# A change to a kernel

A Trainium2 kernel in raw Bass. Each change is traced through the code before it is run; then its result is given, and at the end why.

## The inputs

From the reference program:

~~~python
kernel_name = 'mk_seq_preln_d2_jaxref_r4_515e0a'
~~~

The reference program's inputs, by name, type and shape:

~~~text
L0_attn_x: float32 [4, 1024, 256]
L0_attn_W_in: float32 [256, 1024]
L0_attn_W_A: float32 [512, 16]
L0_attn_W_B: float32 [512, 16]
L0_attn_W_C: float32 [512, 16]
L0_attn_W_out: float32 [512, 256]
L0_attn_norm_w: float32 [512]
L0_ffn_gate_w: float32 [8, 256]
L0_ffn_gate_b: float32 [8]
L0_ffn_w1: float32 [8, 256, 512]
L0_ffn_b1: float32 [8, 512]
L0_ffn_w2: float32 [8, 512, 256]
L0_ffn_b2: float32 [8, 256]
L1_attn_W_qkv: float32 [768, 256]
L1_attn_W_o: float32 [256, 256]
L1_ffn_Wr: float32 [256, 16]
L1_ffn_Wg: float32 [16, 256, 128]
L1_ffn_Wu: float32 [16, 256, 128]
L1_ffn_Wd: float32 [16, 128, 256]
L1_ffn_Sg: float32 [256, 256]
L1_ffn_Su: float32 [256, 256]
L1_ffn_Sd: float32 [256, 256]
~~~

## The kernel

This version passes the check below. Parts that the changes do not touch are left out, as marked.

~~~python
import concourse.bass as bass
from concourse import mybir
from contextlib import ExitStack
FP32 = mybir.dt.float32
FP32R = mybir.dt.float32r
BF16 = mybir.dt.bfloat16
U32 = mybir.dt.uint32
ALU = mybir.AluOpType
ACT = mybir.ActivationFunctionType
AXX = mybir.AxisListType.X
P = 128
H = P // 2
BATCH, SEQ, DM = 4, 1024, 256
TOK = BATCH * SEQ
NT = TOK // P
TPB = SEQ // P
KD = DM // P
# ... lines 18 to 32 left out
    def wait(self):
        self.eng.wait_ge(self.sem, self.base + self.k)
# ... lines 35 to 42 left out
def wait(eng, sem, value):
    if not isinstance(value, int) or value > 0:
        eng.wait_ge(sem, value)
# ... lines 46 to 65 left out
def constants(nc, sb, early, sem):
    c = {}
    c["ident"] = ident = sb("ident", [P, P])
# ... lines 69 to 81 left out
    with nc.Block() as block:
        @block.gpsimd
        def _(pool):
            fills = ((ident, 0.0), (neg_tri, -1.0), (neg_suf, -1.0), (neg_one, -1.0), (one, 1.0),
# ... lines 86 to 89 left out
            nc.gpsimd.affine_select(out=ident[:], in_=ident[:], compare_op=ALU.not_equal, fill=1.0, base=0,
# ... lines 91 to 110 left out
G = 2
NG = NT // G
def front(nc, sb, pb, sem, c, x_in, w_in_dram, w_abc_dram, w_out_dram, norm_w_dram, x1_dram, w_gate_dram, gate_b_dram,
          gathered, kept, E, fetch):
    ident, mhalf, one, neg_one, causal4 = c["ident"], c["mhalf"], c["one"], c["neg_one"], c["causal4"]
# ... lines 116 to 126 left out
    w_gate = sb("w_gate", [P, KD, E])
# ... lines 128 to 133 left out
    xn = sb("xn", [P, B4, DM])
    xnt = sb("xnt", [P, 2, KD, P])
# ... lines 136 to 166 left out
    logits = sb("logits", [P, B4, E])
# ... lines 168 to 175 left out
    both = sb("both", [P, B4 + 1, E], BF16)
# ... lines 177 to 183 left out
    earlier = sb("earlier", [P, P], BF16)
# ... lines 185 to 197 left out
    ps_h = [pb(f"ps_h{h}", [P, DI]) for h in range(2)]
    ps_y = pb("ps_y", [P, KI, P])
    ps_o = pb("ps_o", [P, DM + 1])
    ps_ta = pb("ps_ta", [P, 4, P])
    ps_tb = pb("ps_tb", [P, 4, P])
    ps_s = pb("ps_s", [P, B4, P])
    ps_m = pb("ps_m", [P, DI])
    ps_cum = ps_m[:, 0:5 * S4 + 1]
    ps_abc = ps_m[:, 336:336 + 3 * NS]
    ps_logits = ps_m[:, 384:384 + B4 * E].rearrange("p (b e) -> p b e", e=E)
    ps_rank = ps_m[:, 416:416 + (B4 + 1) * E]
    ps_list = ps_s[:, 0:2, :]
# ... lines 210 to 223 left out
    (r_ln_steps, r_var_ready, r_rstd_ready, r_xn_ready, rt_done, r_xnt_ready, logits_done, logits_taken, sort_steps, soft_steps,
     shifted_ready, exp_ready, top_steps, both_ready, rank_done, row_ready, place_steps, pos_ready, kept_ready, list_steps,
     entry_ready, list_done, list_ready, padded) = (sem("p_" + n) for n in (
        "r_ln_steps", "r_var_ready", "r_rstd_ready", "r_xn_ready", "rt_done", "r_xnt_ready", "logits_done", "logits_taken",
# ... lines 228 to 238 left out
    def live(ch):
        return 0 <= ch < C
    with nc.Block() as block:
        @block.sync
        def _(sp):
# ... lines 244 to 255 left out
            sp.dma_start(w_gate[:], w_gate_dram.rearrange("(k p) n -> p k n", p=P)).then_inc(w_gate_loaded, 16)
# ... lines 257 to 266 left out
            for e0 in range(0, E, 4):
                rows = nc.values_load_multi_w_load_instructions(
                    pad_row[0:1, e0:e0 + 4], engines=[sp.engine], min_val=0, max_val=(E - 1) * CAP + TOK,
                    skip_runtime_bounds_check_because="a row is a region's start and a count of at most all tokens")[1]
# ... lines 271 to 276 left out
        def _(pool):
# ... lines 278 to 283 left out
            def gate(k, b):
                n = B4 * k + b
                pool.wait_ge(gated_ready, n + 1)
                pool.wait_ge(sig_ready, 2 * n + 2)
                nc.gpsimd.tensor_tensor(xi[:, k % 2, b, :], xi[:, k % 2, b, :], sig_z[:, n % 2, :],
                                        ALU.mult).then_inc(xi_ready, 1)
# ... lines 290 to 314 left out
            for k in range(C + 3):
                q, r, u = k - 1, k - 2, k - 3
                if live(k):
                    gate(k, 0)
                if live(r):
                    rsqrt_x1(r)
                if live(k):
                    gate(k, 1)
                    gate(k, 2)
# ... lines 324 to 329 left out
                if live(k):
                    gate(k, 3)
# ... lines 332 to 346 left out
        def _(dve):
# ... lines 348 to 363 left out
            def normalise_x(k, b):
# ... lines 365 to 367 left out
                nc.vector.tensor_scalar(xn[:, b, :], x_t[:, k % 3, b, :], mean_var[:, b, 0:1], rstd[:, b:b + 1],
                                        ALU.subtract, ALU.mult).then_inc(xn_ready, 1)
            def gate(k, b):
                n = B4 * k + b
                dve.wait_ge(sig_ready, 2 * n + 1)
                wait(dve, st_done, k - 1)
                nc.vector.tensor_tensor(xi[:, k % 2, b, :], ps_h[0][:], sig_a[:, n % 2, :], ALU.mult).then_inc(gated_ready, 1)
# ... lines 375 to 431 left out
            def sort(r):
                sort_chain.at(r)
                dve.wait_ge(logits_done, r + 1)
                nc.vector.tensor_tensor(logits[:], ps_logits, gate_b[:].unsqueeze(1).broadcast_to([P, B4, E]),
                                        ALU.add).then_inc(logits_taken, 1)
                dve.wait_ge(logits_taken, r + 1)
                for b in range(B4):
                    sort_chain.step(nc.vector.max(best[:, b, :], logits[:, b, :]))
# ... lines 440 to 443 left out
            def choose(r):
                top_chain.at(r)
                for b in range(B4):
                    top_chain.step(nc.vector.max_index(best_at[:, b, :], best[:, b, :], logits[:, b, :]))
# ... lines 448 to 485 left out
            for k in range(C + 3):
# ... lines 487 to 493 left out
                if live(k):
                    gate(k, 0)
                if live(u):
                    choose(u)
                if live(k):
                    gate(k, 1)
# ... lines 500 to 504 left out
                if live(k):
                    gate(k, 2)
# ... lines 507 to 520 left out
                if live(k):
                    gate(k, 3)
# ... lines 523 to 567 left out
            nc.vector.tensor_copy(tile_list[:], ps_list[0:1, :, 0:n_list]).then_inc(list_ready, 1)
# ... lines 569 to 571 left out
        def _(act):
            def copy_x(k, b):
# ... lines 574 to 576 left out
                nc.scalar.activation(xnt[:, n % 2], ps_ta[:, 0:KD, :], ACT.Copy).then_inc(xnt_ready, 1)
# ... lines 578 to 587 left out
            def copy_xi(k, b):
# ... lines 589 to 591 left out
                nc.scalar.activation(xit[:, n % 2], ps_ta[:], ACT.Copy).then_inc(xit_ready, 1)
            def copy_abc(k, b):
# ... lines 594 to 596 left out
                nc.scalar.activation(abc[:, k % 2, b, :], ps_abc, ACT.Copy).then_inc(abc_ready, 1)
# ... lines 598 to 614 left out
            def copy_bxt(q):
                act.wait_ge(bxt_done, q + 1)
                wait(act, s_done, q)
                nc.scalar.activation(bxt[:], ps_tb[:, 0, :], ACT.Copy).then_inc(bxt_ready, 1)
            def copy_c0(q):
                act.wait_ge(c0_done, q + 1)
                nc.scalar.activation(c0t[:], ps_tb[:], ACT.Copy).then_inc(c0_ready, 1)
            def copy_c1(q):
                act.wait_ge(c1_done, q + 1)
                nc.scalar.activation(c1t[:], ps_tb[:, :, H:P], ACT.Copy).then_inc(c1_ready, 1)
            def copy_cp(q):
                act.wait_ge(cp_done, q + 1)
                wait(act, y_done, B4 * q)
                nc.scalar.activation(cpt[:], ps_tb[:], ACT.Copy).then_inc(cp_ready, 1)
            def take(q, b):
# ... lines 630 to 632 left out
                nc.scalar.activation(ys[:, n % 2], ps_y[:], ACT.Copy).then_inc(ys_ready, 1)
# ... lines 634 to 636 left out
            def copy_x1(r, kd):
                act.wait_ge(rt_done, 2 * r + kd + 1)
                wait(act, logits_done, r)
                nc.scalar.activation(r_xnt[:, kd], ps_tb[:], ACT.Copy).then_inc(r_xnt_ready, 1)
# ... lines 641 to 704 left out
        def _(pe):
            def turn_x(k, b):
# ... lines 707 to 714 left out
                for j in range(KD):
                    last = nc.tensor.transpose(ps_ta[:, j, :], xn[:, b, j * P:(j + 1) * P], ident[:])
                last.then_inc(tx_done, 1)
            def go_in(k, b, h):
# ... lines 719 to 724 left out
                for j in range(KD):
                    last = nc.tensor.matmul(ps_h[h][:], xnt[:, n % 2, j, :], w_in[:, j, h * DI:(h + 1) * DI],
                                            start=(j == 0), stop=(j == KD - 1))
                last.then_inc(xz_done, 1)
            def turn_xi(k, b):
# ... lines 730 to 735 left out
                for j in range(KI):
                    last = nc.tensor.transpose(ps_ta[:, j, :], xi[:, k % 2, b, j * P:(j + 1) * P], ident[:])
# ... lines 738 to 750 left out
            def cumulate(q):
                pe.wait_ge(ea_ready, q + 1)
                wait(pe, logits_taken, q - 1)
# ... lines 754 to 757 left out
            def turn_bx(q):
# ... lines 759 to 763 left out
                nc.tensor.transpose(ps_tb[:, 0, :], bx[:].rearrange("p b n -> p (b n)"), ident[:]).then_inc(bxt_done, 1)
            def turn_c0(q):
                pe.wait_ge(bx_ready, 5 * q + 2)
                pe.wait_ge(bxt_ready, q + 1)
                for b in range(B4):
                    last = nc.tensor.transpose(ps_tb[:, b, :], masked(diag["c0"], b), ident[:])
                last.then_inc(c0_done, 1)
            def turn_c1(q):
                pe.wait_ge(bx_ready, 5 * q + 3)
                pe.wait_ge(c0_ready, q + 1)
                for b in range(B4):
                    last = nc.tensor.transpose(ps_tb[:, b, :], masked(diag["c1"], b), ident[:])
# ... lines 776 to 781 left out
            def turn_cp(q):
                pe.wait_ge(bx_ready, 5 * q + 4)
                for b in range(B4):
                    last = nc.tensor.transpose(ps_tb[:, b, :], masked(diag["p"], b), ident[:])
# ... lines 786 to 811 left out
            def turn_x1(r, kd):
# ... lines 813 to 818 left out
                for b in range(B4):
                    if kd == 0:
                        pe.wait_ge(r_xn_ready, B4 * r + b + 1)
                    last = nc.tensor.transpose(ps_tb[:, b, :], r_xn[:, r % 2, b, kd * P:(kd + 1) * P], ident[:])
                last.then_inc(rt_done, 1)
            def weigh(r, half):
                if half == 0:
# ... lines 826 to 830 left out
                    else:
                        pe.wait_ge(logits_taken, r)
# ... lines 833 to 836 left out
                for b in range(half * 2, half * 2 + 2):
                    for kd in range(KD):
                        last = nc.tensor.matmul(ps_logits[:, b, :], r_xnt[:, kd, b, :], w_gate[:, kd, :],
# ... lines 840 to 842 left out
            def rank(u):
                pe.wait_ge(both_ready, u + 1)
                if live(u + 3):
                    pe.wait_ge(abc_ready, B4 * (u + 3) + 2)
                elif u + 3 > C:
                    pe.wait_ge(logits_taken, u + 1)
                tiles = both[:].rearrange("p b e -> p (b e)")
                nc.tensor.matmul(ps_rank, earlier[:], tiles, start=True, stop=False)
                for j in range(1, B4 + 1):
                    last = nc.tensor.matmul(ps_rank[:, j * E:], all_ones[:], tiles[:, 0:(B4 + 1 - j) * E], start=False, stop=(j == B4))
                last.then_inc(rank_done, 1)
            pe.wait_ge(w_in_loaded, 16)
            turn_x(0, 0)
            for k in range(C + 3):
# ... lines 857 to 906 left out
                if live(u):
                    rank(u)
# ... lines 909 to 933 left out
            for i in range(2):
                last = nc.tensor.matmul(ps_list[0:1, i, :], entry[:, i:i + 1], ident[:], start=True, stop=True)
            last.then_inc(list_done, 1)
RING = 6
def run_experts(nc, sb, pb, sem, c, name, E, gathered, outputs, kept, up, down, weights, late, by_row=False):
    ident = c["ident"]
# ... lines 940 to 943 left out
    relu = b_up is not None
# ... lines 945 to 956 left out
    ps_x = pb(name + "ps_x", [P, KD, P])
    ps_h = [pb(f"{name}ps_h{s}", [P, width]) for s in range(2)]
    ps_ht = [pb(f"{name}ps_ht{s}", [P, blocks, P]) for s in range(2)]
    ps_y = [pb(f"{name}ps_y{s}", [P, DM]) for s in range(2)]
    x_loaded = [sem(f"{name}x_loaded{s}") for s in range(RING)]
    stored = [sem(f"{name}stored{s}") for s in range(RING)]
    xt_done, xt_ready, h_done, sig_ready, gated, h_ready, ht_done, ht_ready, y_done, y_ready = (sem(name + n) for n in (
        "xt_done", "xt_ready", "h_done", "sig_ready", "gated", "h_ready", "ht_done", "ht_ready", "y_done", "y_ready"))
    def entries(eng, t, what, top):
        n = min(4, n_list - t)
        return nc.values_load_multi_w_load_instructions(
            tiles[0:1, what, t:t + n], engines=[eng.engine], min_val=0, max_val=top,
            skip_runtime_bounds_check_because="every entry of the list is a minimum with this bound, or made from one")[1]
    def live(t):
        return 0 <= t < n_list
    with nc.Block() as block:
# ... lines 973 to 999 left out
        def _(pe):
# ... lines 1001 to 1003 left out
            def turn_x(t):
                pe.wait_ge(x_loaded[t % RING], 16 * (t // RING) + 16)
                wait(pe, xt_ready, t)
                for j in range(KD):
                    last = nc.tensor.transpose(ps_x[:, j, :], x_t[:, t % RING, j * P:(j + 1) * P], ident[:])
                last.then_inc(xt_done, 1)
            def go_up(t):
                pe.wait_ge(xt_ready, t + 1)
                wait(pe, h_ready, t - 1)
                for j in range(KD):
                    last = nc.tensor.matmul(ps_h[t % 2][:], xt[:, t % 2, j, :], w_up[:, j, bass.ts(expert[t], width)],
                                            start=(j == 0), stop=(j == KD - 1))
                last.then_inc(h_done, 1)
            def turn_h(t):
                pe.wait_ge(h_ready, t + 1)
                wait(pe, ht_ready, t - 1)
                for j in range(blocks):
                    last = nc.tensor.transpose(ps_ht[t % 2][:, j, :], h[:, t % 2, j * P:(j + 1) * P], ident[:])
# ... lines 1022 to 1031 left out
            for i in range(n_list + 3):
                if live(i):
                    turn_x(i)
                if live(i - 1):
                    go_up(i - 1)
# ... lines 1037 to 1043 left out
        def _(dve):
# ... lines 1045 to 1057 left out
            def finish(t):
                dve.wait_ge(y_done, t + 1)
                wait(dve, stored[t % RING], 16 * (t // RING))
                if b_down is not None:
# ... lines 1062 to 1079 left out
        def _(act):
            def copy_x(t):
                act.wait_ge(xt_done, t + 1)
                wait(act, h_done, t - 1)
                nc.scalar.activation(xt[:, t % 2], ps_x[:], ACT.Copy).then_inc(xt_ready, 1)
# ... lines 1085 to 1088 left out
            def copy_h(t):
                act.wait_ge(ht_done, t + 1)
                wait(act, y_done, t - 1)
                nc.scalar.activation(ht[:, t % 2], ps_ht[t % 2][:], ACT.Relu if relu else ACT.Copy).then_inc(ht_ready, 1)
# ... lines 1093 to 1107 left out
def project_qkv(nc, sb, pb, sem, c, x_dram, outputs, kept, sum_dram, w_qkv_dram, rope_dram, qkt_dram, v_dram, fetch):
    ident, mhalf = c["ident"], c["mhalf"]
    J = 4
    TG = J * P
# ... lines 1112 to 1129 left out
    xn = sb("d_xn", [P, J, DM])
    xnt = sb("d_xnt", [P, KD, TG])
# ... lines 1132 to 1136 left out
    ps_xnt = pb("d_ps_xnt", [P, KD, TG])
    ps_v = pb("d_ps_v", [P, J, DM])
    ps_qk = [pb(f"d_ps_qk{i}", [P, TG]) for i in range(NB)]
# ... lines 1140 to 1156 left out
    def live(g):
        return 0 <= g < groups
    with nc.Block() as block:
# ... lines 1160 to 1287 left out
        def _(act):
            act.wait_ge(w_loaded, 16)
            for n in range(NB):
                which, odd = n // 2, n % 2
                nc.scalar.activation(w_qk[:, :, n, :], w[:, :, which * DM + odd:(which + 1) * DM:2], ACT.Copy).then_inc(w_ready, 1)
            for n in range(NB):
                act.wait_ge(turn_done, n + 1)
                nc.scalar.activation(turn[:, n // 2, bass.ts(n % 2, TG)], ps_qk[n][:], ACT.Copy).then_inc(turn_ready, 1)
            def normalise(g):
                act.wait_ge(bias_ready, g + 1)
                wait(act, xnt_done, KD * g)
                for j in range(J):
                    nc.scalar.activation(xn[:, j, :], x2[:, g % 2, j, :], ACT.Identity, bias=bias[:, j:j + 1],
                                         scale=rstd[:, j:j + 1]).then_inc(xn_ready, 1)
            def copy_xn(g):
                for kd in range(KD):
                    act.wait_ge(xnt_done, KD * g + kd + 1)
                    wait(act, v_done, J * g)
                    nc.scalar.activation(xnt[:, kd, :], ps_xnt[:, kd, :], ACT.Copy).then_inc(xnt_ready, 1)
            def copy_v(g):
                for h in range(2):
# ... lines 1309 to 1311 left out
                    nc.scalar.activation(v_t[:, g % 2, 2 * h:2 * h + 2, :], ps_v[:, 2 * h:2 * h + 2, :], ACT.Copy).then_inc(v_ready, 1)
            def round_qk(g, n):
# ... lines 1314 to 1319 left out
                nc.scalar.activation(hi[:, g % 2, n, :], qk[:, n, :], ACT.Copy).then_inc(hi_ready, 1)
# ... lines 1321 to 1342 left out
        def _(pe):
            pe.wait_ge(spread_ready, 2)
            for n in range(NB):
                for i in range(J):
                    last = nc.tensor.transpose(ps_qk[n][:, bass.ts(i, P)], spread[:, n // 2, J * (n % 2) + i, :], ident[:])
                last.then_inc(turn_done, 1)
            def transpose_x(g):
                wait(pe, xnt_ready, KD * g)
                for kd in range(KD):
                    for j in range(J):
                        if kd == 0:
                            pe.wait_ge(xn_ready, J * g + j + 1)
                        last = nc.tensor.transpose(ps_xnt[:, kd, bass.ts(j, P)], xn[:, j, kd * P:(kd + 1) * P], ident[:])
                    last.then_inc(xnt_done, 1)
            def project_turned(g):
                for n in range(NB):
# ... lines 1359 to 1361 left out
                    for kd in range(KD):
                        if n == 0:
                            pe.wait_ge(xnt_ready, KD * g + kd + 1)
                        last = nc.tensor.matmul(ps_qk[n][:], w_qk[:, kd, n, :], xnt[:, kd, :], start=(kd == 0), stop=(kd == KD - 1))
                    last.then_inc(qk_done, 1)
            def project_v(g):
                for j in range(J):
                    wait(pe, v_ready, 2 * (g - 1) + j // 2 + 1)
                    for kd in range(KD):
                        last = nc.tensor.matmul(ps_v[:, j, :], xnt[:, kd, bass.ts(j, P)], w[:, kd, QK:3 * DM], start=(kd == 0), stop=(kd == KD - 1))
# ... lines 1372 to 1389 left out
def attention(nc, sb, pb, sem, c, q_first, k_first, first_loaded, qkt_dram, v_dram, heads_dram, inv_dram, fetch):
    ident = c["ident"]
# ... lines 1392 to 1411 left out
    ps_s = [pb(f"t_ps_s{i}", [P, STC]) for i in range(RS)]
    ps_st = [pb(f"t_ps_st{i}", [P, STC]) for i in range(RT)]
    ps_o = pb("t_ps_o", [P, 2 * QW])
# ... lines 1415 to 1477 left out
    def live(p):
        return 0 <= p < pairs
    with nc.Block() as block:
# ... lines 1481 to 1583 left out
        def _(act):
            def negate(p):
# ... lines 1586 to 1588 left out
                nc.scalar.activation(neg_max[:, p % 2, :], ps_max(p), ACT.Copy, scale=-1.0).then_inc(neg_ready, 1)
# ... lines 1590 to 1596 left out
            def take_out(p):
# ... lines 1598 to 1600 left out
                nc.scalar.activation(att[:, p % 2, :], ps_o[:], ACT.Copy).then_inc(att_ready, 1)
# ... lines 1602 to 1613 left out
        def _(pe):
            def bank_free(p, x):
                n = place_in_ring[p, x] - RS
                if n >= 0:
                    q, y = ring[n]
                    if y is None:
# ... lines 1620 to 1632 left out
            def transpose_max(p):
                bank_free(p, None)
                pe.wait_ge(piece_ready, NP * p + NP)
                nc.tensor.transpose(ps_max(p), row_max[:, p % 2, :], ident[:]).then_inc(maxt_done, 1)
# ... lines 1637 to 1662 left out
            def keep_busy(i, width):
                nc.tensor.matmul(ps_st[i % 2][:, 0:width], ident[:], c["causal4"][:, 0:width // P, :], start=True, stop=True)
# ... lines 1665 to 1689 left out
def back(nc, sb, pb, sem, c, E, heads_dram, inv_dram, res_dram, gathered, w_o_dram, w_gate_dram, total, xnt,
         shared, kept, fetch):
    ident, mhalf = c["ident"], c["mhalf"]
# ... lines 1693 to 1695 left out
    R, X = 3, 5
    w_o = sb("k_w_o", [P, KD, DM])
    w_gate = sb("k_w_gate", [P, KD, E])
    sums = sb("k_sums", [P, P])
    inv = sb("k_inv", [P, P])
    headst = sb("k_headst", [P, R, KD, G * P])
    inv_t = sb("k_inv_t", [P, R, KD, G * P])
    scaled = sb("k_scaled", [P, 2, KD, G * P])
    res = sb("k_res", [P, R, G, DM])
    stats = sb("k_stats", [P, G, 6])
    mean_var = sb("k_mean_var", [P, 2, G, 2])
    var_eps = sb("k_var_eps", [P, 2, G])
    rstd = sb("k_rstd", [P, 2, G])
    bias = sb("k_bias", [P, 2, G])
    xn = sb("k_xn", [P, X, G, 2, DM + 1])
    token = sb("k_token", [P, NT, 2])
    logits = sb("k_logits", [P, NT, E])
    best_at = sb("k_best_at", [P, G, 8], U32)
    hot = sb("k_hot", [P, G, 2, E])
    both = sb("k_both", [P, G + 1, E], BF16)
    free_row = sb("k_free_row", [P, E])
    row = sb("k_row", [P, G, E])
    hot_row = sb("k_hot_row", [P, G, 2, E])
    pos = sb("k_pos", [P, NT, 2], U32)
    experts = kept["experts"]
    zeros = sb("k_zeros", [P, DM + 1])
    earlier = sb("k_earlier", [P, P], BF16)
    all_ones = sb("k_all_ones", [P, P], BF16)
    region = sb("k_region", [P, E])
    count = sb("k_count", [P, E])
    count_i = sb("k_count_i", [P, E], U32)
    n_tiles = sb("k_n_tiles", [P, E])
    one_e = sb("k_one_e", [P, E])
    end = sb("k_end", [P, E])
    place_no = sb("k_place_no", [P, 1])
    room = sb("k_room", [P, E])
    passed = sb("k_passed", [P, 2, E])
    sums_of = sb("k_sums_of", [P, 2])
# ... lines 1734 to 1742 stand in the diff
    sh = sb("k_sh", [P, FB, G * P])
    ps_g = pb("k_ps_g", [P, FB, G * P])
    ps_u = pb("k_ps_u", [P, FB, G * P])
# ... lines 1746 to 1752 stand in the diff
     exp_ready, list_steps, entry_ready, list_done, list_ready, padded) = (sem("n_" + n) for n in (
        "w_o_loaded", "w_loaded", "sums_loaded", "inv_ready", "inv_stored", "set_up", "scaled_ready", "wo_done", "x_ready",
        "ln_steps", "var_ready", "rstd_ready", "bias_ready", "xn_ready", "xt_done", "xt_ready", "logits_done", "logits_taken", "best_ready", "top_steps", "both_ready", "rank_done",
        "row_ready", "place_steps", "pos_ready", "shifted_ready", "exp_ready", "list_steps", "entry_ready", "list_done",
        "list_ready", "padded"))
    x_loaded = [sem(f"n_x_loaded{s}") for s in range(R)]
    scattered = [sem(f"n_scattered{s}") for s in range(X)]
    places_written, spare_written = sem("n_places_written"), sem("n_spare_written")
    def live(g):
        return 0 <= g < NG
    def going_up(tick):
# ... lines 1764 to 1769 stand in the diff
            def load(g):
                s, batch, w = g % R, g // 4, g % 4
                if g == NG - 4:
                    sp.wait_ge(inv_stored, 16)
                wait(sp, x_ready, g - R + 1)
                pairs = slice(batch * PAIRS, (batch + 1) * PAIRS)
                for kd, part in ((0, 3 - w), (1, w)):
                    cols = slice(kd * QW, (kd + 1) * QW)
                    sp.dma_start(headst[:, s, kd, :], heads_dram[pairs, part * 32:part * 32 + HD, cols]).then_inc(x_loaded[s], 16)
                    sp.dma_start(inv_t[:, s, kd, :], inv_dram[pairs, part:part + 1, cols]
                                 .broadcast_to([PAIRS, HD, QW])).then_inc(x_loaded[s], 16)
                sp.dma_start(res[:, s], res_dram[g * G * P:(g + 1) * G * P, :].rearrange("(j p) n -> p j n", p=P)).then_inc(x_loaded[s], 16)
            load(0)
            load(1)
            load(2)
            sp.dma_start(sums[:], sums_of_batch(heads_dram, BATCH - 1)).then_inc(sums_loaded, 16)
            for g in range(3, NG):
                if g == 7:
                    sp.wait_ge(inv_ready, 1)
                    sp.dma_start(inverse_of_batch(inv_dram, BATCH - 1), inv[:]).then_inc(inv_stored, 16)
                load(g)
            sp.wait_ge(set_up, 11)
            sp.wait_ge(spare_written, 1)
            for e in range(E):
                sp.dma_start(gathered[E * CAP + e * P:E * CAP + (e + 1) * P, :], zeros[:]).then_inc(padded, 16)
            sp.wait_ge(list_ready, 1)
            for e0 in range(0, E, 4):
                rows = nc.values_load_multi_w_load_instructions(
                    pad_row[0:1, e0:e0 + 4], engines=[sp.engine], min_val=0, max_val=(E - 1) * CAP + TOK,
                    skip_runtime_bounds_check_because="a row is a region's start and a count of at most all tokens")[1]
                for at in rows:
                    sp.dma_start(gathered[bass.ds(at, P), :], zeros[:]).then_inc(padded, 16)
            sp.wait_ge(padded, 32 * E)
        @block.gpsimd
        def _(pool):
# ... lines 1805 to 1821 left out
            def scatter(g, j):
# ... lines 1823 to 1825 left out
                for i in range(2):
                    nc.gpsimd.indirect_dma_start(
                        out=gathered[:, :], out_offset=bass.IndirectOffsetOnAxis(ap=pos[:, g * G + j, i:i + 1], axis=0),
                        in_=xn[:, g % X, j, i, :], in_offset=None).then_inc(scattered[g % X], 16)
# ... lines 1830 to 1835 left out
                    scatter(tick - 3, 1)
            for s in range(X):
                pool.wait_ge(scattered[s], 32 * G * len(range(s, NG, X)))
        @block.vector
        def _(dve):
            norm_chain = Chain(dve, ln_steps, 2 * G)
            top_chain = Chain(dve, top_steps, 2 * G + 2)
            place_chain = Chain(dve, place_steps, 2)
            def invert():
                dve.wait_ge(sums_loaded, 16)
                nc.vector.reciprocal(inv[:], sums[:]).then_inc(inv_ready, 1)
            def scale(g):
                dve.wait_ge(x_loaded[g % R], 80 * (g // R) + 80)
                wait(dve, wo_done, g - 1)
                nc.vector.tensor_tensor(scaled[:, g % 2], headst[:, g % R], inv_t[:, g % R], ALU.mult).then_inc(scaled_ready, 1)
            def add_res(g):
                dve.wait_ge(wo_done, g + 1)
                nc.vector.tensor_tensor(total[:, g * G:(g + 1) * G], res[:, g % R], ps_wo[g % 2][:], ALU.add).then_inc(x_ready, 1)
            def measure(g):
                dve.wait_ge(x_ready, g + 1)
                norm_chain.at(g)
                for j in range(G):
                    norm_chain.step(nc.vector.bn_stats(stats[:, j, :], total[:, g * G + j, :]))
                norm_chain.wait()
                for j in range(G):
                    norm_chain.step(nc.vector.bn_aggr(mean_var[:, g % 2, j, :], stats[:, j, :]))
                norm_chain.wait()
                nc.vector.tensor_scalar(var_eps[:, g % 2], mean_var[:, g % 2, :, 1], LN_EPS, None, ALU.add).then_inc(var_ready, 1)
            def centre(g):
                dve.wait_ge(rstd_ready, g + 1)
                wait(dve, xn_ready, G * (g - 1))
                nc.vector.scalar_tensor_tensor(out=bias[:, g % 2], in0=mean_var[:, g % 2, :, 0], scalar=-1.0, in1=rstd[:, g % 2],
                                               op0=ALU.mult, op1=ALU.mult).then_inc(bias_ready, 1)
            def choose(g):
# ... lines 1870 to 1876 stand in the diff
                    top_chain.step(nc.vector.max(best[:, t, :], logits[:, t, :]))
                top_chain.wait()
                for j, t in enumerate(tiles):
                    top_chain.step(nc.vector.max_index(best_at[:, j, :], best[:, t, :], logits[:, t, :]))
                top_chain.wait()
                top_chain.link(nc.vector.tensor_copy(best_all[:, these, :], best_at[:, :, 0:2]))
                top_chain.link(nc.vector.tensor_tensor(hot[:].rearrange("p j i e -> p (j i) e"),
                                                       experts[:].unsqueeze(1).broadcast_to([P, 2 * G, E]),
                                                       best_all[:, these, :].rearrange("p j i -> p (j i)").unsqueeze(2).broadcast_to([P, 2 * G, E]),
                                                       ALU.is_equal))
                wait(dve, rank_done, g)
                nc.vector.tensor_tensor(both[:, 0:G], hot[:, :, 0, :], hot[:, :, 1, :], ALU.add).then_inc(both_ready, 1)
            def gate(k):
                dve.wait_ge(sig_ready, k + 1)
                nc.vector.tensor_tensor(sh[:], ps_g[:], sh[:], ALU.mult).then_inc(gated, 1)
                dve.wait_ge(gated, k + 1)
                dve.wait_ge(u_done, k + 1)
                nc.vector.tensor_tensor(sh[:], ps_u[:], sh[:], ALU.mult).then_inc(h_ready, 1)
            def add_shared(k):
                dve.wait_ge(y_done, k + 1)
                dve.wait_ge(xn_ready, G * (k + 1))
                these = total[:, k * G:(k + 1) * G]
                nc.vector.tensor_tensor(these, these, ps_g[:],
                                        ALU.add).then_inc(y_added, 1)
            def place(g):
                place_chain.at(g)
                dve.wait_ge(rank_done, g + 1)
                wait(dve, row_ready, 2 * g)
                nc.vector.tensor_tensor(row[:], free_row[:].unsqueeze(1).broadcast_to([P, G, E]),
                                        ps_rank[:, 0:G * E].rearrange("p (j e) -> p j e", e=E), ALU.add).then_inc(row_ready, 1)
                dve.wait_ge(row_ready, 2 * g + 1)
                nc.vector.tensor_tensor(free_row[:], free_row[:], ps_rank[:, G * E:(G + 1) * E], ALU.add).then_inc(row_ready, 1)
                place_chain.link(nc.vector.tensor_tensor(hot_row[:], hot[:], row[:].unsqueeze(2).broadcast_to([P, G, 2, E]), ALU.mult))
                place_chain.link(nc.vector.reduce_sum(pos_f_all[:, g * G:(g + 1) * G, :], hot_row[:], AXX))
                nc.vector.tensor_copy(pos[:, g * G:(g + 1) * G, :], pos_f_all[:, g * G:(g + 1) * G, :]).then_inc(pos_ready, 1)
            scale(0)
            scale(1)
            dve.wait_ge(set_up, 11)
            for tick in range(NG + 2):
# ... lines 1916 to 1921 stand in the diff
                    centre(tick)
                if live(tick + 2):
                    scale(tick + 2)
                if tick == 2:
                    invert()
                if tick == NG + 1:
                    nc.vector.tensor_tensor(soft[:], logits[:], best[:, :, 0:1].broadcast_to([P, NT, E]), ALU.subtract).then_inc(shifted_ready, 1)
# ... lines 1929 to 1938 stand in the diff
            nc.vector.tensor_copy(pad_row[:], free_row[0:1, :]).then_inc(list_ready, 1)
            chain.link(nc.vector.tensor_tensor(count[:], free_row[:], region[:], ALU.subtract))
            chain.link(nc.vector.tensor_scalar(count_i[:], count[:], float(P - 1), None, ALU.add))
            chain.link(nc.vector.tensor_scalar(count_i[:], count_i[:], P.bit_length() - 1, None, ALU.logical_shift_right))
            chain.link(nc.vector.tensor_copy(n_tiles[:], count_i[:]))
            chain.step(nc.vector.tensor_scalar(room[:], n_tiles[:], -float(P), float(CAP), ALU.mult, ALU.add))
            chain.link(nc.vector.tensor_tensor_scan(end[:], one_e[:], n_tiles[:], 0.0, ALU.mult, ALU.add))
            chain.link(nc.vector.tensor_scalar(passed[:, 0], end[:], place_no[:], None, ALU.is_le))
            chain.link(nc.vector.tensor_tensor(passed[:, 1], passed[:, 0], room[:], ALU.mult))
            chain.link(nc.vector.reduce_sum(sums_of[:], passed[:], AXX))
            nc.vector.tensor_scalar(entry[:, 0:1], sums_of[:, 0:1], float(E - 1), None, ALU.min).then_inc(entry_ready, 1)
            nc.vector.scalar_tensor_tensor(out=entry[:, 1:2], in0=place_no[:], scalar=float(P), in1=sums_of[:, 1:2], op0=ALU.mult,
                                           op1=ALU.add).then_inc(entry_ready, 1)
            dve.wait_ge(list_done, 1)
            nc.vector.tensor_copy(tile_list[:], ps_list[0:1, :, 0:n_list]).then_inc(list_ready, 1)
            dve.wait_ge(list_ready, 2)
        @block.scalar
        def _(act):
            for kd in range(KD):
                act.dma_start(w_o[:, kd, :], w_o_dram.rearrange("(u e) n -> u e n", e=2 * HD)[:, kd * HD:(kd + 1) * HD, :]).then_inc(w_o_loaded, 16)
            act.dma_start(w_gate[:], w_gate_dram.rearrange("(k p) n -> p k n", p=P)).then_inc(w_loaded, 16)
            def normalise(g):
                act.wait_ge(bias_ready, g + 1)
                if g >= X:
                    act.wait_ge(scattered[g % X], 32 * G * (g // X))
                for j in range(G):
                    nc.scalar.activation(xn[:, g % X, j, :, 0:DM], total[:, g * G + j, :].unsqueeze(1).broadcast_to([P, 2, DM]), ACT.Identity,
                                         bias=bias[:, g % 2, j:j + 1], scale=rstd[:, g % 2, j:j + 1]).then_inc(xn_ready, 1)
                if g == 0:
                    act.wait_ge(set_up, 11)
# ... lines 1969 to 1975 stand in the diff
                nc.scalar.activation(sh[:], ps_g[:], ACT.Sigmoid).then_inc(sig_ready, 1)
            for g in range(NG):
                if g == 2:
                    fetch(act)
                normalise(g)
                copy_x(g)
                if going_up(g + 1) is not None:
                    sigmoid(going_up(g + 1))
            act.wait_ge(shifted_ready, 2)
            nc.scalar.activation(soft[:], soft[:], ACT.Exp).then_inc(exp_ready, 1)
            nc.scalar.activation(soft_best[:], soft_best[:], ACT.Exp).then_inc(exp_ready, 1)
            act.wait_ge(exp_ready, 2)
        @block.tensor
        def _(pe):
            def attend(g):
                pe.wait_ge(scaled_ready, g + 1)
                wait(pe, x_ready, g - 1)
                for j in range(G):
                    for kd in range(KD):
                        last = nc.tensor.matmul(ps_wo[g % 2][:, j, :], scaled[:, g % 2, kd, j * P:(j + 1) * P], w_o[:, kd, :],
# ... lines 1996 to 2013 stand in the diff
                pe.wait_ge(both_ready, g + 1)
                tiles = both[:].rearrange("p j e -> p (j e)")
                nc.tensor.matmul(ps_rank, earlier[:], tiles, start=True, stop=False)
                for j in range(1, G + 1):
                    last = nc.tensor.matmul(ps_rank[:, j * E:], all_ones[:], tiles[:, 0:(G + 1 - j) * E], start=False, stop=(j == G))
                last.then_inc(rank_done, 1)
            def go_up(k):
                cols = slice(k * G * P, (k + 1) * G * P)
                if k == 0:
                    pe.wait_ge(shared_loaded, 48)
                wait(pe, y_added, k)
                for f in range(FB):
                    for kd in range(KD):
                        last = nc.tensor.matmul(ps_g[:, f, :], w_up[:, kd, f * P:(f + 1) * P], xnt[:, kd, cols], start=(kd == 0), stop=(kd == KD - 1))
                last.then_inc(g_done, 1)
                for f in range(FB):
                    for kd in range(KD):
                        last = nc.tensor.matmul(ps_u[:, f, :], w_up[:, kd, FS + f * P:FS + (f + 1) * P], xnt[:, kd, cols],
                                                start=(kd == 0), stop=(kd == KD - 1))
                last.then_inc(u_done, 1)
            def go_down(k):
                pe.wait_ge(h_ready, k + 1)
                for j in range(G):
                    for f in range(FB):
                        last = nc.tensor.matmul(ps_g[:, j, :], sh[:, f, j * P:(j + 1) * P], w_down[:, f, :], start=(f == 0), stop=(f == FB - 1))
                last.then_inc(y_done, 1)
            pe.wait_ge(w_o_loaded, 32)
            attend(0)
            for tick in range(NG + 2):
                if live(tick + 1):
# ... lines 2044 to 2059 stand in the diff
            last.then_inc(list_done, 1)
def finish(nc, sb, pb, sem, c, outputs, kept, total, xnt, weights, out_dram):
    w_up, w_down, w_loaded = weights
    FB = FS // P
    R = 4
    ye = sb("f_ye", [P, R, 2, G, DM])
    y = sb("f_y", [P, 2, G, DM])
    sig = sb("f_sig", [P, 2, FB, G * P])
    act_g = sb("f_act_g", [P, 2, FB, G * P])
    ht = sb("f_ht", [P, 2, FB, G * P])
    ps_g = [pb(f"f_ps_g{s}", [P, FB, G * P]) for s in range(2)]
    ps_u = [pb(f"f_ps_u{s}", [P, FB, G * P]) for s in range(2)]
    ps_y = [pb(f"f_ps_y{s}", [P, G, DM]) for s in range(2)]
    g_done, u_done, y_done, sig_ready, gated, h_ready, one_added, two_added, summed = (sem("f_" + n) for n in (
        "g_done", "u_done", "y_done", "sig_ready", "gated", "h_ready", "one_added", "two_added", "summed"))
    loaded = [sem(f"f_loaded{s}") for s in range(R)]
    stored = [sem(f"f_stored{s}") for s in range(2)]
    NS = NG - SHARED_BACK
    order = []
    for k in range(NS + 1):
        order += [k] if k < SHARED_BACK else []
        order += [SHARED_BACK + k - 1] if k else []
    turn = {g: q for q, g in enumerate(order)}
    def live(k):
        return 0 <= k < NS
    with nc.Block() as block:
        @block.vector
        def _(dve):
            def gate(k):
                dve.wait_ge(sig_ready, k + 1)
                nc.vector.tensor_tensor(act_g[:, k % 2], ps_g[k % 2][:], sig[:, k % 2], ALU.mult).then_inc(gated, 1)
                dve.wait_ge(gated, k + 1)
                dve.wait_ge(u_done, k + 1)
                wait(dve, y_done, k - 1)
                nc.vector.tensor_tensor(ht[:, k % 2], ps_u[k % 2][:], act_g[:, k % 2], ALU.mult).then_inc(h_ready, 1)
# ... lines 2095 to 2113 left out
            for k in range(NS + 1):
                if live(k):
                    gate(k)
# ... lines 2117 to 2148 left out
        def _(pe):
            def go_up(k):
                cols = slice((SHARED_BACK + k) * G * P, (SHARED_BACK + k + 1) * G * P)
                for f in range(FB):
                    for kd in range(KD):
                        last = nc.tensor.matmul(ps_g[k % 2][:, f, :], w_up[:, kd, f * P:(f + 1) * P],
                                                xnt[:, kd, cols], start=(kd == 0), stop=(kd == KD - 1))
                last.then_inc(g_done, 1)
                wait(pe, h_ready, k - 1)
                for f in range(FB):
                    for kd in range(KD):
                        last = nc.tensor.matmul(ps_u[k % 2][:, f, :], w_up[:, kd, FS + f * P:FS + (f + 1) * P],
                                                xnt[:, kd, cols], start=(kd == 0), stop=(kd == KD - 1))
                last.then_inc(u_done, 1)
# ... lines 2163 to 2171 left out
            for k in range(NS + 1):
                if live(k):
                    wait(pe, gated, k - 1)
                    go_up(k)
                if live(k - 1):
                    go_down(k - 1)
def build(nc, x, w_in, w_abc, w_out, norm_w, gate_w, gate_b, w1, b1, w2, b2, w_qkv, w_o, rope, w_route, w_gu, w_d,
# ... lines 2179 to 2196 left out
        return {"E": E, "pos": sb("pos_all", [P, NT, 2], U32), "prob": sb("prob_all", [P, NT, 2]),
                "tiles": sb("tile_list", [1, 2, 2 * NT + E - 1], U32), "best_at": sb("best_all", [P, NT, 2]),
                "pos_f": sb("pos_f_all", [P, NT, 2]), "moved": sb("moved", [P, E]), "shift": sb("shift", [P, NT, 2]),
                "experts": sb("experts", [P, E])}
# ... lines 2201 to 2206 left out
    with ExitStack() as whole:
        keep = lambda n, s, d=FP32: whole.enter_context(nc.sbuf_tensor(n, s, d))
        sem = lambda n: whole.enter_context(nc.semaphore(n))
# ... lines 2210 to 2240 left out
        kept.update(best=wsb("r1_best", [P, NT, 8]), soft=wsb("r1_soft", [P, NT, E1]), soft_best=wsb("r1_soft_best", [P, NT, 2]),
                    sum=wsb("r1_soft_sum", [P, NT]), inv=wsb("r1_soft_inv", [P, NT]), steps=Chain(nc.vector, sem("r1_settled"), 3))
# ... lines 2243 to 2251 left out
    steps, E = kept["steps"], kept["E"]
# ... lines 2253 to 2336 left out
~~~

## The check

Each version is built for the chip and then run in the instruction-level simulator with its race detector on. The run must end, and the outputs must be finite and agree with the reference within bounds. A version can fail by a data race, a semaphore race, a deadlock, NaN or inf, wrong values, a read of memory that it has not written, or a refusal by the build. The simulator fills memory that was never written with NaN and refuses most reads of bytes that still belong to an earlier tile.

## Change 1, to the kernel above

~~~diff
--- before.py
+++ after.py
@@ -1734,9 +1734,9 @@
     entry = sb("k_entry", [P, 2])
     pad_row = sb("k_pad_row", [1, E], U32)
     ps_wo = [pb(f"k_ps_wo{s}", [P, G, DM]) for s in range(2)]
-    ps_xnt = [pb(f"k_ps_xnt{s}", [P, KD, G * P]) for s in range(2)]
-    ps_l = pb("k_ps_l", [P, 2 * DM])
-    ps_logits = ps_l[:, 0:G * E].rearrange("p (j e) -> p j e", e=E)
+    ps_xnt = pb("k_ps_xnt", [P, KD, G * P])
+    ps_l = [pb(f"k_ps_l{s}", [P, 2 * DM]) for s in range(2)]
+    ps_logits = [ps_l[s][:, 0:G * E].rearrange("p (j e) -> p j e", e=E) for s in range(2)]
     ps_r = pb("k_ps_r", [P, 2 * DM])
     w_up, w_down, shared_loaded = shared
     FB = FS // P
@@ -1746,7 +1746,7 @@
     g_done, u_done, sig_ready, gated, h_ready, y_done, y_added = (sem("n_" + n) for n in (
         "g_done", "u_done", "sig_ready", "gated", "h_ready", "y_done", "y_added"))
     ps_rank = ps_r[:, 0:(G + 1) * E]
-    ps_list = ps_l[:, DM:2 * DM].rearrange("p (i n) -> p i n", n=P)
+    ps_list = ps_l[0][:, DM:2 * DM].rearrange("p (i n) -> p i n", n=P)
     (w_o_loaded, w_loaded, sums_loaded, inv_ready, inv_stored, set_up, scaled_ready, wo_done, x_ready, ln_steps, var_ready,
      rstd_ready, bias_ready, xn_ready, xt_done, xt_ready, logits_done,
      logits_taken, best_ready, top_steps, both_ready, rank_done, row_ready, place_steps, pos_ready, shifted_ready,
@@ -1764,6 +1764,8 @@
         return (tick - FIRST_SHARED) // 2 if tick >= FIRST_SHARED and (tick - FIRST_SHARED) % 2 == 0 and tick < FIRST_SHARED + 2 * SHARED_BACK else None
     def coming_down(tick):
         return going_up(tick - 1)
+    def adding(tick):
+        return going_up(tick - 2)
     with nc.Block() as block:
         @block.sync
         def _(sp):
@@ -1870,7 +1872,7 @@
                 tiles = range(g * G, (g + 1) * G)
                 these = slice(g * G, (g + 1) * G)
                 dve.wait_ge(logits_done, g + 1)
-                nc.vector.tensor_copy(logits[:, these, :], ps_logits).then_inc(logits_taken, 1)
+                nc.vector.tensor_copy(logits[:, these, :], ps_logits[g % 2]).then_inc(logits_taken, 1)
                 top_chain.at(g)
                 dve.wait_ge(logits_taken, g + 1)
                 for t in tiles:
@@ -1916,6 +1918,10 @@
                 if live(tick):
                     add_res(tick)
                     measure(tick)
+                if coming_down(tick) is not None:
+                    gate(coming_down(tick))
+                if adding(tick) is not None:
+                    add_shared(adding(tick))
                 if live(tick - 2):
                     choose(tick - 2)
                 if live(tick):
@@ -1929,10 +1935,6 @@
                     nc.vector.tensor_tensor(soft_best[:], best[:, :, 0:2], best[:, :, 0:1].broadcast_to([P, NT, 2]), ALU.subtract).then_inc(shifted_ready, 1)
                 if live(tick - 2):
                     place(tick - 2)
-                if going_up(tick) is not None:
-                    gate(going_up(tick))
-                if coming_down(tick) is not None:
-                    add_shared(coming_down(tick))
             chain = Chain(dve, list_steps, 9)
             chain.at(0)
             dve.wait_ge(row_ready, 2 * NG)
@@ -1969,7 +1971,7 @@
                 nc.scalar.activation(xn[:, g % X, :, :, DM], token[:, g * G:(g + 1) * G, :], ACT.Copy).then_inc(places_written, 1)
             def copy_x(g):
                 act.wait_ge(xt_done, g + 1)
-                nc.scalar.activation(xnt[:, :, g * G * P:(g + 1) * G * P], ps_xnt[g % 2][:], ACT.Copy).then_inc(xt_ready, 1)
+                nc.scalar.activation(xnt[:, :, g * G * P:(g + 1) * G * P], ps_xnt[:], ACT.Copy).then_inc(xt_ready, 1)
             def sigmoid(k):
                 act.wait_ge(g_done, k + 1)
                 wait(act, y_done, k)
@@ -1996,18 +1998,18 @@
                                                 start=(kd == 0), stop=(kd == KD - 1))
                 last.then_inc(wo_done, 1)
             def turn_x(g):
-                wait(pe, xt_ready, g - 1)
+                wait(pe, xt_ready, g)
                 for j in range(G):
                     pe.wait_ge(xn_ready, G * g + j + 1)
                     for kd in range(KD):
-                        last = nc.tensor.transpose(ps_xnt[g % 2][:, kd, j * P:(j + 1) * P], xn[:, g % X, j, 0, kd * P:(kd + 1) * P], ident[:])
+                        last = nc.tensor.transpose(ps_xnt[:, kd, j * P:(j + 1) * P], xn[:, g % X, j, 0, kd * P:(kd + 1) * P], ident[:])
                 last.then_inc(xt_done, 1)
             def weigh(g):
                 pe.wait_ge(xt_ready, g + 1)
-                wait(pe, logits_taken, g)
+                wait(pe, logits_taken, g - 1)
                 for j in range(G):
                     for kd in range(KD):
-                        last = nc.tensor.matmul(ps_logits[:, j, :], xnt[:, kd, (g * G + j) * P:(g * G + j + 1) * P], w_gate[:, kd, :],
+                        last = nc.tensor.matmul(ps_logits[g % 2][:, j, :], xnt[:, kd, (g * G + j) * P:(g * G + j + 1) * P], w_gate[:, kd, :],
                                                 start=(kd == 0), stop=(kd == KD - 1))
                 last.then_inc(logits_done, 1)
             def rank(g):
@@ -2044,16 +2046,16 @@
                     attend(tick + 1)
                 if live(tick - 1):
                     turn_x(tick - 1)
-                if live(tick - 2):
-                    rank(tick - 2)
+                if going_up(tick) is not None:
+                    go_up(going_up(tick))
                 if live(tick - 1):
                     if tick == 1:
                         pe.wait_ge(w_loaded, 16)
                     weigh(tick - 1)
-                if going_up(tick) is not None:
-                    go_up(going_up(tick))
                 if coming_down(tick) is not None:
                     go_down(coming_down(tick))
+                if live(tick - 2):
+                    rank(tick - 2)
             pe.wait_ge(entry_ready, 2)
             for i in range(2):
                 last = nc.tensor.matmul(ps_list[0:1, i, :], entry[:, i:i + 1], ident[:], start=True, stop=True)
~~~

### Trace

1. The diff, in order.
 - PSUM: `ps_xnt` goes from two tiles to one. `ps_l` goes from one tile to two, and `ps_logits` becomes a list over them.
 - `ps_list` is now columns DM:2*DM of `ps_l[0]`.
 - New helper `adding(tick)` is `going_up(tick - 2)`.
 - DVE `choose` reads `ps_logits[g % 2]`.
 - DVE loop: `gate` moves from `going_up(tick)` at the end to `coming_down(tick)` after `measure`. `add_shared` moves from `coming_down(tick)` to `adding(tick)`.
 - ACT `copy_x` reads the single `ps_xnt`.
 - PE `turn_x` waits `xt_ready` for g (was g - 1). `weigh` waits `logits_taken` for g - 1 (was g) and writes `ps_logits[g % 2]`.
 - PE loop: `go_up` moves before `weigh`, and `rank` moves to the end.

2. Space. G = 2 and DM = 256, so a `ps_wo` tile holds 2*256*4 = 2048 bytes, one bank. `ps_xnt` is KD*G*P = 512 fp32, one bank; each `ps_l` is 512 fp32, one bank. The other three are `ps_r`, `ps_g` and `ps_u`. The old set is 2+2+1+1 plus g and u; the new set is 2+1+2+1 plus the same. The total is unchanged, and no tile grows, so the swap is neutral.

3. Single `ps_xnt`: can the transposes of group g overwrite data that ACT still reads? `wait(pe, xt_ready, g)` needs g copies. For g = 0 there is no wait; for g = 1 it needs copy 0; for g = 15 it needs copy 14. ACT increments `xt_ready` on the copy itself. The Trainium skill's PSUM page treats a PE write against an ACT read in one bank as a collision, so this wait must cover the whole bank. It does.

4. Two `ps_l` banks. `weigh(g)` writes bank g % 2, last read by `choose(g-2)`, whose copy is increment g-1 of `logits_taken`. The wait asks for exactly g-1. At g = 2 it needs 1, the copy of group 0; at g = 15 it needs 14, the copy of group 13. Meanwhile `choose(g-1)` may read the other bank, which is no collision. `choose(g)` waits `logits_done` g+1.

5. `ps_list` in `ps_l[0]`. PE writes it after `pe.wait_ge(entry_ready, 2)`. The last reader of bank 0 is `choose(14)`; both `entry` ops come after the loop on DVE, and `choose(14)` ends with `logits_taken` waited. PE's own `weigh(14)` and `weigh(15)` precede. Its matmuls use `start=True`, and the logits there are already taken. No stale accumulation follows.

6. `go_up` before `weigh`: does it read `xnt` columns not yet copied? Formerly `weigh(T-1)` had waited `xt_ready` T. Now the last wait is `turn_x(T-1)`'s T-1, so groups 0 to T-2 are present. `go_up(k)` needs group k = (T - FIRST_SHARED)/2, which is at most T-2 for every FIRST_SHARED of 2 or more. The value of FIRST_SHARED is in a line left out. `fetch(act)` at g == 2 and the name suggest a later tick, but they do not fix it.

7. Is there a cycle around the moved `gate`? Let T be a tick with `going_up(T)` = k.
 - PE at T: `attend(T+1)`, `turn_x(T-1)`, then `go_up(k)`, which waits `y_added` for k.
 - That increment is `add_shared(k-1)`, now at DVE tick T. In front of it stand `add_res(T)`, needing `attend(T)` from PE tick T-1, and `measure(T)`. It waits `y_done` k from `go_down(k-1)` at PE tick T-1. All of these lie behind PE.
 - ACT iteration T-1 does `copy_x(T-1)`, fed by `turn_x(T-1)`, which precedes `go_up`. Then `sigmoid(k)` waits `g_done`. That order fits.
 - PE then runs `weigh(T-1)`, needing `copy_x(T-1)`, which stands before the sigmoid, and `logits_taken` T-2, from DVE tick T-1.
 - `rank(T-2)` waits `both_ready` T-1 from `choose(T-2)` at DVE tick T, after `add_shared(k-1)`. That choose needs `weigh(T-2)` from PE tick T-1.
 - `place(T-2)` then needs that rank, which waits on nothing later than `choose(T-2)`.

8. The next tick, T+1. DVE runs `add_res(T+1)` (`attend(T+1)`, done at PE tick T), `measure`, then `gate(k)`, needing `sig_ready` k+1 and `u_done` k+1, both from tick T work. PE's `go_down(k)` waits `h_ready` k+1 from that gate. Before it PE needs `turn_x(T)` and `weigh(T)`, hence `normalise(T)`, hence `centre(T)` at DVE tick T, and `logits_taken` T-1... `weigh(T)` waits `logits_taken` T-1, from `choose(T-2)` at DVE tick T. `normalise(T)` also waits a scatter of group T-5, placed at DVE tick T-3. No edge points forward, so no cycle forms.

9. The banks of the shared expert. `ps_g`: `go_up(k)` writes; sigmoid reads; gate reads after `sig_ready`; `go_down(k)` overwrites after `h_ready`; `add_shared(k)` reads after `y_done`; `go_up(k+1)` waits `y_added` k+1. `ps_u`: the second gate op reads and `h_ready` k+1 precedes `go_down(k)`, itself before `go_up(k+1)` on PE. `sh`: `sigmoid(k+1)` waits `y_done` k+1, after the matmuls that read it. The delay opens no gap here.

10. `total` in `add_shared(k)`: is ACT's `normalise(k)` still reading? `dve.wait_ge(xn_ready, G * (k + 1))` stays in the function. `gate` placed between `measure` and `choose` touches neither chain's tiles, and its own read-after-write keeps `dve.wait_ge(gated, k + 1)`.

11. Rank at the end of the tick. `ps_rank` is rewritten by `rank(g)` after `both_ready` g+1, an op that DVE issues after both `row_ready` reads of `place(g-1)`. The Trainium skill says the VectorE queue is strict FIFO; the wait itself is unaltered by the diff, and moving rank later on PE only delays the write.

12. Last trips: can `adding` fall off the loop? Ticks run 0 to NG+1 = 17. ACT's `going_up(g + 1)` bounds the last up tick by 16. If it were 16, `gate` lands at 17 but `add_shared` at 18 would never run, losing one group's sum. If it is 15 or less, the add is at 17 or earlier and the loop holds it. FIRST_SHARED and SHARED_BACK are defined in lines left out; nothing printed puts the last at 16.

13. Weighing. Every printed reuse is closed by a count that matches its buffer depth, and no cycle appears. The riskiest new access is `weigh(g)` writing the bank that `choose(g-2)` reads, closed by `wait(pe, logits_taken, g - 1)`. The remaining doubt is the unprinted constants of steps 6 and 12, where the likelier loss would be a dropped add with wrong values. The forecast is a pass.

Verdict before the run: it passes the check (chance of passing: 77 in 100).

### Result

The version passed the check. It also gave the right result on a Trainium2 chip.

## Why change 1 passed

A near version failed with a data race:

~~~text
PsumBankConflict: PSUM bank conflict (core 0): PE WRITE(k_ps_l) and the earlier DVE READ(k_ps_l) both use PSUM bank 4, partitions 0-31, and nothing orders them: the earlier instruction is DVE instruction #2572 and engine PE is only synchronized with DVE instructions through #2565.
Prior Instruction I-23090 : DVE TensorCopy wait:S[n_logits_done]>=1 out=[dt.float32@k_logits_set:[[512, 128], [1, 32]]] in=[dt.float32@k_ps_l_set:[[512, 128], [1, 32]]]  update:S[n_logits_taken]++1
[cut]
~~~

From that version to this one:

~~~diff
--- before.py
+++ after.py
@@ -1735,7 +1735,7 @@
     pad_row = sb("k_pad_row", [1, E], U32)
     ps_wo = [pb(f"k_ps_wo{s}", [P, G, DM]) for s in range(2)]
-    ps_xnt = [pb(f"k_ps_xnt{s}", [P, KD, G * P]) for s in range(2)]
-    ps_l = pb("k_ps_l", [P, 2 * DM])
-    ps_logits = [ps_l[:, s * G * E:(s + 1) * G * E].rearrange("p (j e) -> p j e", e=E) for s in range(2)]
+    ps_xnt = pb("k_ps_xnt", [P, KD, G * P])
+    ps_l = [pb(f"k_ps_l{s}", [P, 2 * DM]) for s in range(2)]
+    ps_logits = [ps_l[s][:, 0:G * E].rearrange("p (j e) -> p j e", e=E) for s in range(2)]
     ps_r = pb("k_ps_r", [P, 2 * DM])
     w_up, w_down, shared_loaded = shared
@@ -1747,5 +1747,5 @@
         "g_done", "u_done", "sig_ready", "gated", "h_ready", "y_done", "y_added"))
     ps_rank = ps_r[:, 0:(G + 1) * E]
-    ps_list = ps_l[:, DM:2 * DM].rearrange("p (i n) -> p i n", n=P)
+    ps_list = ps_l[0][:, DM:2 * DM].rearrange("p (i n) -> p i n", n=P)
     (w_o_loaded, w_loaded, sums_loaded, inv_ready, inv_stored, set_up, scaled_ready, wo_done, x_ready, ln_steps, var_ready,
      rstd_ready, bias_ready, xn_ready, xt_done, xt_ready, logits_done,
@@ -1972,5 +1972,5 @@
             def copy_x(g):
                 act.wait_ge(xt_done, g + 1)
-                nc.scalar.activation(xnt[:, :, g * G * P:(g + 1) * G * P], ps_xnt[g % 2][:], ACT.Copy).then_inc(xt_ready, 1)
+                nc.scalar.activation(xnt[:, :, g * G * P:(g + 1) * G * P], ps_xnt[:], ACT.Copy).then_inc(xt_ready, 1)
             def sigmoid(k):
                 act.wait_ge(g_done, k + 1)
@@ -1999,9 +1999,9 @@
                 last.then_inc(wo_done, 1)
             def turn_x(g):
-                wait(pe, xt_ready, g - 1)
+                wait(pe, xt_ready, g)
                 for j in range(G):
                     pe.wait_ge(xn_ready, G * g + j + 1)
                     for kd in range(KD):
-                        last = nc.tensor.transpose(ps_xnt[g % 2][:, kd, j * P:(j + 1) * P], xn[:, g % X, j, 0, kd * P:(kd + 1) * P], ident[:])
+                        last = nc.tensor.transpose(ps_xnt[:, kd, j * P:(j + 1) * P], xn[:, g % X, j, 0, kd * P:(kd + 1) * P], ident[:])
                 last.then_inc(xt_done, 1)
             def weigh(g):
~~~

The riskiest edit is letting `weigh` run one group ahead: `wait(pe, logits_taken, g - 1)` no longer orders PE behind the DVE copy of group g-1. That is safe only because group g writes `ps_logits[g % 2]`, a view of `ps_l[g % 2]`, a separate tile. With `G, DM` of 2 and 256, each `ps_l` tile is 512 fp32, 2048 bytes, one whole bank. The copy of group g-2, the last reader of that bank, is increment g-1, which the wait demands.

The near version kept one `ps_l` and cut both `ps_logits` halves from its columns. Its message names a PE write of `k_ps_l` against the DVE read in `TensorCopy`, bank 4, partitions 0-31. The printed prior instruction waits `n_logits_done` >= 1, so it is the copy of group 0; the writer is likely `weigh(1)`, whose wait asks for 0 and so emits nothing. Disjoint columns do not help: the Trainium skill's PSUM page says to guard by bank × quadrant, not by address, and the message applies that rule.

The second `ps_l` takes the bank given up by the second `ps_xnt`. `wait(pe, xt_ready, g)` keeps the transposes behind the ACT copy of group g-1 in the one left.

The trace in hindsight. The forecast was right. Step 4 decided it, with step 2's bank sizes and step 3 for `ps_xnt`. Step 6 (whether `go_up` finds its `xnt` columns copied) and step 12 (whether the last `adding` tick falls inside the loop) rested on `FIRST_SHARED` and `SHARED_BACK`, which are not printed; the pass settles both for the constants used. Step 7's tick order is consistent with the run ending.

To carry over. When a wait on a PSUM reader is loosened by one turn, check that the alternating buffers are in different banks, not just different columns of one tile, and that any tile cut to a single buffer has its own wait tightened by one.
